# A change to a kernel

A Trainium2 kernel in Tile for eight cores. Each change is traced through the code before it is run; then its result is given, and at the end why.

## The inputs

From the reference program:

~~~python
kernel_name = 'mk_adaln_d1_jaxref_r8_0d29f3'
_drawn_inputs = setup_float32
def setup_float32(seed: int=0):
    np.random.seed(seed)
    _w = jnp.asarray
    def _L0_attn_setup():
        import jax, jax.numpy as jnp
        import numpy as np
        EPS = 1.1920929e-07
        def _rms(x):
            return x * jax.lax.rsqrt(jnp.mean(x * x, axis=-1, keepdims=True) + EPS)
        key = jax.random.key(0)
        k0, k1, k2, k3 = jax.random.split(key, 4)
        B, S, D, DFF = (4, 256, 256, 1024)
        x = jax.random.normal(k0, (B, S, D), dtype=jnp.float32)
        w_qkv = jax.random.normal(k1, (3 * D, D), dtype=jnp.float32) * 0.02
        w_swiglu = jax.random.normal(k2, (2 * DFF, D), dtype=jnp.float32) * 0.02
        w_out = jax.random.normal(k3, (D, DFF), dtype=jnp.float32) * 0.02
        return {'x': x, 'w_qkv': w_qkv, 'w_swiglu': w_swiglu, 'w_out': w_out}
    _L0_attn_in = _L0_attn_setup()
    def _L0_ffn_setup():
        import jax, jax.numpy as jnp
        import numpy as np
        DIM_IN = 256
        DIM_HIDDEN = 1024
        key = jax.random.key(0)
        k_x, k_g, k_u, k_d = jax.random.split(key, 4)
        s_in = 1.0 / np.sqrt(DIM_IN)
        s_hid = 1.0 / np.sqrt(DIM_HIDDEN)
        x = jax.random.normal(k_x, (4, 256, DIM_IN), dtype=jnp.float32)
        w_gate = jax.random.uniform(k_g, (DIM_HIDDEN, DIM_IN), jnp.float32, -s_in, s_in)
        w_up = jax.random.uniform(k_u, (DIM_HIDDEN, DIM_IN), jnp.float32, -s_in, s_in)
        w_down = jax.random.uniform(k_d, (DIM_IN, DIM_HIDDEN), jnp.float32, -s_hid, s_hid)
        return {'x': x, 'w_gate': w_gate, 'w_up': w_up, 'w_down': w_down}
    _L0_ffn_in = _L0_ffn_setup()
    _L0_c = _w((lambda *s: np.random.randn(*s).astype(np.float32) * 0.05)(1, 256))
    _L0_wmod = _w((lambda *s: np.random.randn(*s).astype(np.float32) * 0.05)(256, 6 * 256) * 256 ** (-0.5))
    _d = {'L0_attn_x': _L0_attn_in['x'], 'L0_attn_w_qkv': _L0_attn_in['w_qkv'], 'L0_attn_w_swiglu': _L0_attn_in['w_swiglu'], 'L0_attn_w_out': _L0_attn_in['w_out'], 'L0_ffn_w_gate': _L0_ffn_in['w_gate'], 'L0_ffn_w_up': _L0_ffn_in['w_up'], 'L0_ffn_w_down': _L0_ffn_in['w_down'], 'L0_c': _L0_c, 'L0_wmod': _L0_wmod}
    _x0 = _d['L0_attn_x']
    _d['L0_attn_x'] = jax.random.normal(jax.random.fold_in(jax.random.key(0), 1), (1, 2048, 256), dtype=_x0.dtype)
    del _x0
    return _d
def setup_float32(seed=0):
    import zlib
    import numpy as np
    out = dict(_drawn_inputs(seed))
    spreads = {}
    factors = {'L0_attn_w_qkv': 8.0,
     'L0_attn_w_swiglu': 8.0,
     'L0_attn_w_out': 8.0,
     'L0_ffn_w_gate': 8.0,
     'L0_ffn_w_up': 8.0,
     'L0_ffn_w_down': 8.0}
    for name, (base, spread) in spreads.items():
        noise = np.random.default_rng([zlib.crc32(name.encode()), seed]).standard_normal(out[name].shape)
        drawn = base * np.exp(spread * noise) if base else spread * noise
        out[name] = jnp.asarray(drawn.astype(out[name].dtype))
    for name, factor in factors.items():
        out[name] = (out[name] * factor).astype(out[name].dtype)
    return out
def setup_inputs():
    return {k: jnp.asarray(v).astype(jnp.bfloat16) for k, v in setup_float32(0).items()}
~~~

## The kernel

This version passes the check below.

~~~python
import concourse.bass as bass
from concourse import mybir
from concourse.libnrt import PhysicalAddress, logical_to_physical_core_id
from concourse.kernels.custom_comms.operand import get_peer_info
F32 = mybir.dt.float32
BF = mybir.dt.bfloat16
ALU = mybir.AluOpType
AF = mybir.ActivationFunctionType
ET = mybir.EngineType
CORES = 8
P = 128
D = 256
H = 1024
RMS_EPS = 1.1920929e-07
QK_SCALE = 4096.0
EPS2 = QK_SCALE * QK_SCALE * RMS_EPS
LN_EPS = 1e-05
GROUP = [list(range(CORES))]
ALL = ("core_a", "core_b", "hbm")
PIECES = ((0, 1, 8), (1, 1, 4), (1, 4, 8))
def input_shard_spec():
    return {
        "L0_attn_x": (None, ALL, None),
        "L0_attn_w_swiglu": (ALL, None),
        "L0_attn_w_out": (None, ALL),
        "L0_ffn_w_gate": (ALL, None),
        "L0_ffn_w_up": (ALL, None),
        "L0_ffn_w_down": (None, ALL),
    }
def _to_rank0(arm):
    base = arm.logical - arm.logical % CORES
    at = lambda r: PhysicalAddress.from_phys(
        logical_to_physical_core_id(base + r, arm.node_id_4) % 128, node_id=arm.node_id_4
    )
    return arm.logical % CORES, at
def kernel(tc, ins, outs):
    nc = tc.nc
    pe, act, dve, pool, sp = nc.tensor, nc.scalar, nc.vector, nc.gpsimd, nc.sync
    x_d = ins["L0_attn_x"]
    out = outs[0]
    with (
        tc.sbuf_pool(name="sb", bufs=1) as sb,
        tc.psum_pool(name="ps", bufs=1) as ps,
        tc.manual_schedule(engines={ET.PE, ET.Activation, ET.DVE}),
    ):
        def S(name, shape, dt=F32):
            return sb.tile(shape, dt, name=name)
        def B(i, name, shape, dt=F32):
            return ps.tile(list(shape), dt, name=name, tag=f"b{i}", bufs=1)
        x = S("x", [P, 2, D], BF)
        c_sb = S("c_sb", [P, 2], BF)
        wqkv = S("wqkv", [P, 6, D], BF)
        wqkv_v = ins["L0_attn_w_qkv"].rearrange("(c p) d -> p c d", p=P)
        wmod_v = ins["L0_wmod"].rearrange("(p k) (s c) -> p k s c", k=2, s=6)
        wmod_a = S("wmod_a", [P, 2, 2, D], BF)
        wmod_g = S("wmod_g", [P, 2, 2, D], BF)
        wmod_b = S("wmod_b", [P, 2, 2, D], BF)
        wsw = S("wsw", [P, 2, D], BF)
        wsh = S("wsh", [P, 4, D], BF)
        sp.dma_start(out=x[:], in_=x_d[0].rearrange("(t p) d -> p t d", p=P))
        act.dma_start(out=c_sb[:], in_=ins["L0_c"][0].rearrange("(p k) -> p k", k=2))
        act.preload_act_table_set("natural_log_exp_and_others")
        sp.dma_start(out=wqkv[:, 2:4], in_=wqkv_v[:, 2:4])
        sp.dma_start(out=wmod_a[:], in_=wmod_v[:, :, 0:2])
        sp.dma_start(out=wqkv[:, 4:6], in_=wqkv_v[:, 4:6])
        sp.dma_start(out=wsw[:], in_=ins["L0_attn_w_swiglu"].rearrange("(i p) d -> p i d", p=P))
        sp.dma_start(out=wqkv[:, 0:2], in_=wqkv_v[:, 0:2])
        sp.dma_start(out=wmod_g[:], in_=wmod_v[:, :, 2:6:3])
        sp.dma_start(out=wsh[:, 1, :], in_=ins["L0_ffn_w_gate"][:, :])
        sp.dma_start(out=wsh[:, 2, :], in_=ins["L0_ffn_w_up"][:, :])
        for i, w in ((0, "attn_w_out"), (3, "ffn_w_down")):
            sp.dma_start(
                out=wsh[:, i, :].rearrange("p (k f) -> p k f", k=2),
                in_=ins[f"L0_{w}"].rearrange("(k p) f -> p k f", k=2),
            )
        sp.dma_start(out=wmod_b[:], in_=wmod_v[:, :, 3:5])
        ones = S("ones", [P, P], BF)
        dve.memset(ones[:], 1.0)
        inv128 = S("inv128", [P, 2, P], BF)
        pool.memset(inv128[:], 1.0 / P)
        warm_rhs = S("warm_rhs", [P, 512], BF)
        dve.memset(warm_rhs[:], 0.0)
        ident = S("ident", [P, P], BF)
        pool.affine_select(
            out=ident[:], in_=ones[:], pattern=[[-1, P]], compare_op=ALU.is_equal, fill=0.0, base=0, channel_multiplier=1
        )
        eps_ln = S("eps_ln", [P, 1])
        dve.memset(eps_ln[:], LN_EPS)
        neg_half = S("neg_half", [P, 2])
        pool.memset(neg_half[:], -0.5)
        tri = S("tri", [P, P], BF)
        pool.affine_select(
            out=tri[:], in_=ones[:], pattern=[[1, P]], compare_op=ALU.is_ge, fill=0.0, base=0, channel_multiplier=-1
        )
        plus_a = S("plus_a", [P, 4])
        pool.memset(plus_a[:, 0:2], 0.0)
        pool.memset(plus_a[:, 2:4], 1.0)
        allt = [S(f"allt{i}", [P, CORES, 2]) for i in range(2)]
        ones8 = S("ones8", [P, CORES, CORES])
        pool.memset(ones8[:], 1.0)
        below = S("below", [P, CORES, CORES])
        pool.affine_select(
            out=below[:],
            in_=ones8[:],
            pattern=[[1, CORES], [-1, CORES]],
            compare_op=ALU.is_gt,
            fill=0.0,
            base=0,
            channel_multiplier=0,
        )
        cc_ = S("cc_", [P, 2])
        th = S("th", [P, 2])
        sc1 = S("sc1", [P, 2])
        sc2 = S("sc2", [P, 2])
        sc = S("sc", [P, 2], BF)
        pool.tensor_scalar(cc_[:], c_sb[:], -80.0, None, ALU.max)
        act.activation(th[:], cc_[:], AF.Exp, scale=-1.0)
        pid = pool.partition_id()
        before = S("before", [P, 1, CORES])
        pool.tensor_copy(before[:], below[:, bass.ds(pid, 1), :])
        warm_ps = B(6, "warm_ps", [P, 512])
        def warm(n, cols=512, dst=None):
            for _ in range(n):
                pe.matmul(
                    (warm_ps if dst is None else dst)[:, 0:cols],
                    lhsT=ones[:],
                    rhs=warm_rhs[:, 0:cols],
                    start=True,
                    stop=True,
                )
        def copy(eng, o, i, scale=1.0):
            if eng is dve:
                dve.tensor_copy(o, i)
            else:
                act.activation(o, i, AF.Copy, scale=scale)
        def mod_cols(m, w, sc):
            for i in range(4):
                for k in range(2):
                    pe.matmul(
                        m[:, i : i + 1],
                        lhsT=w[:, k, i // 2, (i % 2) * P : (i % 2 + 1) * P],
                        rhs=sc[:, k : k + 1],
                        start=k == 0,
                        stop=k == 1,
                    )
        warm(6)
        warm(1, 256)
        st = [S(f"st{t}", [P, 6]) for t in range(2)]
        mv = [S(f"mv{t}", [P, 2]) for t in range(2)]
        lnv = [S(f"lnv{t}", [P, 1]) for t in range(2)]
        rstd = [S(f"rstd{t}", [P, 1]) for t in range(2)]
        xn = [S(f"xn{t}", [P, D], BF) for t in range(2)]
        def xnorm(t):
            dve.tensor_scalar(xn[t][:], x[:, t, :], mv[t][:, 0:1], rstd[t][:], ALU.subtract, ALU.mult)
        dve.bn_stats(st[0][:], x[:, 0, :])
        dve.bn_aggr(mv[0][:], st[0][:])
        dve.bn_stats(st[1][:], x[:, 1, :])
        dve.tensor_scalar(sc1[:], th[:], 1.0, None, ALU.add)
        dve.bn_aggr(mv[1][:], st[1][:])
        dve.reciprocal(sc2[:], sc1[:])
        for t in range(2):
            act.activation(lnv[t][:], mv[t][:, 1:2], AF.Ln, bias=eps_ln[:])
            act.activation(rstd[t][:], lnv[t][:], AF.Exp, scale=-0.5)
        xnorm(0)
        dve.tensor_tensor(sc[:], sc2[:], c_sb[:], ALU.mult)
        xnorm(1)
        wqkvT = S("wqkvT", [P, 2, 3 * D], BF)
        def w_T(bank, c0):
            w_ps = B(bank, f"w_ps{c0}", [P, 2, 2, P], BF)
            for k in range(2):
                for c in range(2):
                    pe.transpose(w_ps[:, k, c, :], wqkv[:, c0 + c, k * P : (k + 1) * P], ident[:])
            return w_ps
        def wT_copy(eng, w_ps, c0, scale=1.0):
            copy(
                eng,
                wqkvT[:, :, c0 * P : (c0 + 2) * P],
                w_ps[:].rearrange("p k c m -> p k (c m)"),
                scale,
            )
        wk_ps = w_T(0, 2)
        wT_copy(act, wk_ps, 2, QK_SCALE)
        xT_ps = {(t, j): B(((4, 3), (2, 6))[t][j], f"xT_ps{t}{j}", [P, P], BF) for t in range(2) for j in range(2)}
        m_ps = B(7, "m_ps", [P, 4])
        mod_cols(m_ps, wmod_a, sc)
        for t, j in ((0, 1), (0, 0), (1, 0), (1, 1)):
            pe.transpose(xT_ps[t, j][:], xn[t][:, j * P : (j + 1) * P], ident[:])
        wv_ps = w_T(1, 4)
        mod_a = S("mod_a", [P, 4])
        dve.tensor_tensor(mod_a[:], m_ps[:], plus_a[:], ALU.add)
        hTs = {(t, j): S(f"hT{t}{j}", [P, P], BF) for t in range(2) for j in range(2)}
        hT = lambda t, j: hTs[t, j][:]
        for t, j in ((0, 1), (0, 0), (1, 0), (1, 1)):
            if j:
                act.activation(hT(t, j), xT_ps[t, j][:], AF.Identity, scale=mod_a[:, 3:4], bias=mod_a[:, 1:2])
            else:
                dve.tensor_scalar(hT(t, j), xT_ps[t, j][:], mod_a[:, 2:3], mod_a[:, 0:1], ALU.mult, ALU.add)
        wT_copy(dve, wv_ps, 4)
        sw = [S(f"sw{i}", [P, 2, P], BF) for i in range(2)]
        swall = [S(f"swall{i}", [P, CORES, 2, P], BF) for i in range(2)]
        woall = S("woall", [P, CORES, 2, P], BF)
        wall = S("wall", [P, CORES, 6, P], BF)
        recv = [S(f"recv{i}", [P, CORES, D], BF) for i in range(2)]
        cc_cm = tc.collective(
            replica_groups=GROUP,
            shared_outs=[allt[0][:], allt[1][:], swall[0][:], swall[1][:], woall[:], wall[:], recv[0][:], recv[1][:]],
            sems=6 + len(PIECES),
        )
        cc = cc_cm.__enter__()
        def sw_T(dst, i):
            for k in range(2):
                pe.transpose(dst[:, k, :], wsw[:, i, k * P : (k + 1) * P], ident[:])
        def sw_send(i, ps_):
            copy(dve, sw[i][:].rearrange("p c m -> p (c m)"), ps_.rearrange("p c m -> p (c m)"))
        def sw_broadcast(i):
            return cc.remote_dma_broadcast_einops(
                swall[i][:], sw[i][:], remote_sem=cc.sems[(2, 4)[i]], repeat="R p c f -> S p R c f"
            )
        kk = [B((4, 6)[t], f"kk{t}", [P, D]) for t in range(2)]
        vv = B(3, "vv", [P, 2, D])
        def proj(dst, t, lo):
            for j in range(2):
                pe.matmul(
                    dst,
                    lhsT=hT(t, j),
                    rhs=wqkvT[:, j, lo : lo + D],
                    start=j == 0,
                    stop=j == 1,
                )
        gram = [B((7, 5)[t], f"gram{t}", [P, P]) for t in range(2)]
        for t in range(2):
            proj(kk[t][:], t, D)
            for j in range(2):
                pe.matmul(gram[t][:], lhsT=hT(t, j), rhs=hT(t, j), start=j == 0, stop=j == 1)
        wq_ps = w_T(0, 0)
        sw_ps = B(2, "sw_ps", [P, 2, P], BF)
        sw_T(sw_ps, 0)
        proj(vv[:, 0, :], 0, 2 * D)
        mg_ps = B(5, "mg_ps", [P, 4])
        mod_cols(mg_ps, wmod_g, sc)
        gu_ps = B(7, "gu_ps", [P, 6, P], BF)
        for i in range(2):
            for k in range(2):
                pe.transpose(gu_ps[:, 2 * i + k, :], wsh[:, 1 + i, k * P : (k + 1) * P], ident[:])
        proj(vv[:, 1, :], 1, 2 * D)
        shf = S("shf", [P, 6, P], BF)
        msq2 = S("msq2", [P, 2])
        msq = [msq2[:, t : t + 1] for t in range(2)]
        r2 = S("r2", [P, 2])
        r = [r2[:, t : t + 1] for t in range(2)]
        lo_ = [S(f"lo{t}", [P, 1]) for t in range(2)]
        rk = [S(f"rk{t}", [P, 1]) for t in range(2)]
        scr = S("scr", [P, D], BF)
        scr2 = S("scr2", [P, P], BF)
        ss = [S(f"ss{t}", [P, 1]) for t in range(4)]
        for t in range(2):
            act.activation(scr[:], kk[t][:], AF.Square, accum_out=ss[t][:])
        for t in range(2):
            dve.tensor_tensor_reduce(
                out=scr2[:],
                in0=gram[t][:],
                in1=ident[:],
                scale=EPS2 / D,
                scalar=EPS2 * RMS_EPS,
                op0=ALU.mult,
                op1=ALU.add,
                accum_out=msq[t],
            )
            pool.tensor_tensor(r[t], msq[t], neg_half[:, 0:1], ALU.pow)
        def rms_scale(t, dst, ln, ssq):
            return (
                lambda: act.activation(ln[:], ssq[:], AF.Ln, scale=1.0 / D, bias=msq[t]),
                lambda: act.activation(dst[:], ln[:], AF.Exp, scale=-0.5),
            )
        def rms_scales(dst, ln, ssq):
            for step in range(2):
                for t in range(2):
                    rms_scale(t, dst[t], ln[t], ssq[t])[step]()
        rms_scales(rk, lo_, ss[0:2])
        tri_r = [S(f"tri_r{t}", [P, P], BF) for t in range(2)]
        def tri_r_(t):
            dve.tensor_scalar(tri_r[t][:], tri[:], r[t], EPS2**0.5, ALU.mult, ALU.mult)
        dve.tensor_scalar(
            wqkvT[:, :, 0:D].rearrange("p k (c m) -> p k c m", c=2), wq_ps[:], -QK_SCALE, None, ALU.mult
        )
        sw_send(0, sw_ps[:])
        inc_s = sw_broadcast(0)
        mg = S("mg", [P, 4])
        dve.tensor_copy(mg[:], mg_ps[:])
        tri_r_(0)
        def gu_copy(i):
            copy(
                dve,
                shf[:, 2 * i : 2 * i + 2].rearrange("p c m -> p (c m)"),
                gu_ps[:, 2 * i : 2 * i + 2].rearrange("p c m -> p (c m)"),
            )
        gu_copy(0)
        tri_r_(1)
        sgn = S("sgn", [P, 4])
        gabs = S("gabs", [P, 4])
        gate = S("gate", [P, 4])
        pool.tensor_scalar(sgn[:], mg[:], 0.0, -0.5, ALU.is_ge, ALU.add)
        pool.tensor_tensor(gabs[:], sgn[:], mg[:], ALU.mult)
        pool.tensor_scalar(gabs[:], gabs[:], 0.125, 4.0, ALU.max, ALU.mult)
        pool.tensor_tensor(gate[:], gabs[:], sgn[:], ALU.mult)
        dg = {0: S("dga", [P, 2, P], BF), 3: S("dgb", [P, 2, P], BF)}
        def diag(i, k):
            pool.tensor_scalar(dg[i][:, k, :], ident[:], gate[:, i // 3 * 2 + k : i // 3 * 2 + k + 1], None, ALU.mult)
        q_ps = [B((1, 2)[t], f"q_ps{t}", [P, D]) for t in range(2)]
        for t in range(2):
            proj(q_ps[t][:], t, 0)
        sw_T(gu_ps[:, 4:6], 1)
        vw = [S(f"vw{t}", [P, 2 * D], BF) for t in range(2)]
        tot = [S(f"tot{i}", [P, 2]) for i in range(2)]
        for t in range(2):
            act.activation(vw[t][:, D : 2 * D], kk[t][:], AF.Exp, scale=rk[t][:])
            dve.tensor_tensor(vw[t][:, 0:D], vv[:, t, :], vw[t][:, D : 2 * D], ALU.mult)
        t_ps = B(0, "t_ps", [P, 4])
        r_col = lambda t: tri_r[t][:, P - 1 : P]
        cw = B(4, "cw", [P, 2, 2 * P])
        ckv = B(5, "ckv", [P, 2, 2 * P])
        def cumsum(dst, lo, tris, row):
            for j in range(2):
                f = slice(lo + j * P, lo + (j + 1) * P)
                pe.matmul(dst[:, j, 0:P], lhsT=vw[0][:, f], rhs=tris[0], start=True, stop=True)
                pe.matmul(dst[:, j, P : 2 * P], lhsT=vw[0][:, f], rhs=row, start=True, stop=False)
                pe.matmul(dst[:, j, P : 2 * P], lhsT=vw[1][:, f], rhs=tris[1], start=False, stop=True)
        def sums(dst, lo, one_of):
            for j in range(2):
                f = slice(lo + j * P, lo + (j + 1) * P)
                for t in range(2):
                    pe.matmul(t_ps[:, dst + j : dst + j + 1], lhsT=vw[t][:, f], rhs=one_of(t), start=t == 0, stop=t == 1)
        def tot_send(i):
            dve.tensor_copy(tot[i][:], t_ps[:, 2 * i : 2 * i + 2])
            return cc.remote_dma_broadcast_einops(
                allt[i][:], tot[i][:], remote_sem=cc.sems[(0, 5)[i]], repeat="R p f -> S p R f"
            )
        sums(2, D, lambda t: ones[:, 0:1])
        inc1 = tot_send(1)
        cumsum(cw, D, (tri[:], tri[:]), ones[:])
        sums(0, 0, r_col)
        cumsum(ckv, 0, (tri_r[0][:], tri_r[1][:]), r_col(0).to_broadcast([P, P]))
        diag(0, 0)
        gu_copy(1)
        sw_send(1, gu_ps[:, 4:6])
        inc = tot_send(0)
        inc_s1 = sw_broadcast(1)
        diag(0, 1)
        diag(3, 0)
        diag(3, 1)
        cc.wait_inc(cc.sems[5], inc1, acquire=[allt[1][:]])
        cc.wait_inc(cc.sems[0], inc, acquire=[allt[0][:]])
        cc.wait_inc(cc.sems[2], inc_s, acquire=[swall[0][:]])
        cc.wait_inc(cc.sems[4], inc_s1, acquire=[swall[1][:]])
        e = S("e", [P, 2, D], BF)
        lq = [S(f"lq{t}", [P, 1]) for t in range(2)]
        rq = [S(f"rq{t}", [P, 1]) for t in range(2)]
        ope = {}
        def e_(t, j):
            c = slice(j * P, (j + 1) * P)
            act.activation(e[:, t, c], q_ps[t][:, c], AF.Exp, scale=rq[t][:])
        def sq(t):
            act.activation(scr[:], q_ps[t][:], AF.Square, accum_out=ss[2 + t][:])
        lr = [rms_scale(t, rq[t], lq[t], ss[2 + t]) for t in range(2)]
        sq(0)
        lr[0][0]()
        sq(1)
        lr[0][1]()
        lr[1][0]()
        e_(0, 0)
        lr[1][1]()
        e_(0, 1)
        e_(1, 0)
        e_(1, 1)
        def one_T(t, j):
            ope[t, j] = B(((0, 1), (6, 2))[t][j], f"ope{t}{j}", [P, P])
            pe.matmul(ope[t, j][:], lhsT=ones[:], rhs=inv128[:, 0, :], start=True, stop=False)
        def e_T(t, j):
            pe.matmul(ope[t, j][:], lhsT=e[:, t, j * P : (j + 1) * P], rhs=ident[:], start=False, stop=True)
        cwc = S("cwc", [P, 2, 2 * P])
        def sh_T(bank, i):
            sh_ps = B(bank, f"sh{i}", [P, 2, P])
            for k in range(2):
                pe.matmul(
                    sh_ps[:, k, :], lhsT=wsh[:, i, k * P : (k + 1) * P], rhs=dg[i][:, k, :], start=True, stop=True
                )
            return sh_ps
        sho = S("sho", [P, 2, P], BF)
        one_T(0, 0)
        mb_ps = B(7, "mb_ps", [P, 4])
        mod_cols(mb_ps, wmod_b, sc)
        sh0_ps = sh_T(3, 0)
        e_T(0, 0)
        one_T(0, 1)
        e_T(0, 1)
        one_T(1, 0)
        copy(dve, cwc[:].rearrange("p j t -> p (j t)"), cw[:].rearrange("p j t -> p (j t)"))
        mod_b = S("mod_b", [P, 4])
        den = S("den", [P, 2, 2 * P])
        lden = S("lden", [P, 2, 2 * P])
        rden = S("rden", [P, 2, 2 * P])
        yT = S("yT", [P, 2, 2 * P], BF)
        carry = [S(f"carry{i}", [P, 1]) for i in range(4)]
        parts = S("parts", [P, 4, CORES])
        def carries(i):
            dve.tensor_tensor_reduce(
                out=parts[:, i, :],
                in0=allt[i // 2][:, :, i % 2],
                in1=before[:, 0, :],
                scale=1.0,
                scalar=1e-06 if i >= 2 else 0.0,
                op0=ALU.mult,
                op1=ALU.add,
                accum_out=carry[i][:],
            )
        carries(2)
        carries(3)
        dve.tensor_tensor(mod_b[:], mb_ps[:], plus_a[:], ALU.add)
        copy(act, sho[:].rearrange("p c m -> p (c m)"), sh0_ps[:].rearrange("p c m -> p (c m)"))
        e_T(1, 0)
        one_T(1, 1)
        e_T(1, 1)
        inc_o = cc.remote_dma_broadcast_einops(woall[:], sho[:], remote_sem=cc.sems[3], repeat="R p c f -> S p R c f")
        o = {}
        def attn_x(t):
            o[t] = B((3, 7)[t], f"o{t}", [P, D])
            pe.matmul(o[t][:], lhsT=ident[:], rhs=x[:, t, :], start=True, stop=False)
            for j in range(2):
                pe.matmul(
                    o[t][:, j * P : (j + 1) * P],
                    lhsT=hT(t, j),
                    rhs=dg[0][:, j, :],
                    start=False,
                    stop=False,
                )
        attn_x(0)
        attn_x(1)
        sh3_ps = sh_T(6, 3)
        def den_(t):
            ts = slice(t * P, (t + 1) * P)
            for j in range(2):
                dve.scalar_tensor_tensor(
                    den[:, j, ts], cwc[:, j, ts], carry[2 + j][:], ope[t, j][:], ALU.add, ALU.mult
                )
        carries(0)
        den_(0)
        carries(1)
        den_(1)
        for j in range(2):
            act.activation(lden[:, j, 0:P], den[:, j, 0:P], AF.Ln)
        for j in range(2):
            act.activation(rden[:, j, 0:P], lden[:, j, 0:P], AF.Exp, scale=-1.0)
        act.activation(lden[:, :, P : 2 * P], den[:, :, P : 2 * P], AF.Ln)
        act.activation(rden[:, :, P : 2 * P], lden[:, :, P : 2 * P], AF.Exp, scale=-1.0)
        def y_(t):
            ts = slice(t * P, (t + 1) * P)
            for j in range(2):
                dve.scalar_tensor_tensor(
                    yT[:, j, ts], ckv[:, j, ts], carry[j][:], rden[:, j, ts], ALU.add, ALU.mult
                )
        y_(0)
        copy(dve, shf[:, 4:6].rearrange("p c m -> p (c m)"), sh3_ps[:].rearrange("p c m -> p (c m)"))
        inc_w = cc.remote_dma_broadcast_einops(wall[:], shf[:], remote_sem=cc.sems[1], repeat="R p c f -> S p R c f")
        y_(1)
        act.preload_act_table_set("silu_and_others")
        def mm_T(dst, wT, lo, n, inT, t):
            for c in range(n):
                for k in range(2):
                    pe.matmul(
                        dst[:, c, :], lhsT=wT(lo + c, k), rhs=inT[:, k, t * P : (t + 1) * P], start=k == 0, stop=k == 1
                    )
        def gate_half(bank, lo, hi, t, inT, gW, pieces=1):
            g_ps = B(bank, "g_ps", [P, hi - lo, P])
            mm_T(g_ps, gW, lo, hi - lo, inT, t)
            s = sb.tile([P, 4, P], BF, name="s", tag="s", bufs=4)
            n = (hi - lo) // pieces
            for i in range(0, hi - lo, n):
                act.activation(s[:, i : i + n, :], g_ps[:, i : i + n, :], AF.Silu)
            return s
        def up_half(a, bank, lo, hi, t, inT, uW, s):
            u_ps = B(bank, "u_ps", [P, hi - lo, P])
            mm_T(u_ps, uW, lo, hi - lo, inT, t)
            def mult(pieces=1, of=None):
                n = (hi - lo) // pieces
                for i in range(0, hi - lo, n) if of is None else (of,):
                    dve.tensor_tensor(a[:, lo + i : lo + i + n, :], u_ps[:, i : i + n, :], s[:, i : i + n, :], ALU.mult)
            return mult
        def up_gate(a, lo, hi, t, banks, inT, gW, uW, late=False, pieces=1):
            s = gate_half(banks[0], lo, hi, t, inT, gW, pieces)
            mult = up_half(a, banks[1], lo, hi, t, inT, uW, s)
            if late:
                return mult
            mult(pieces)
        def up_gate1(a, gu, lo, t, inT, gW, uW):
            mm_T(gu[:, 0, 1:2], gW, lo + 1, 1, inT, t)
            mm_T(gu[:, 1], uW, lo, 2, inT, t)
            s = sb.tile([P, 4, P], BF, name="s", tag="s", bufs=4)
            act.activation(s[:, 0:2, :], gu[:, 0], AF.Silu)
            dve.tensor_tensor(a[:, lo : lo + 2, :], gu[:, 1], s[:, 0:2, :], ALU.mult)
        sg_w = lambda ch, k: swall[ch // 4][:, 4 + ch % 4, k, :]
        su_w = lambda ch, k: swall[ch // 4][:, ch % 4, k, :]
        fg_w = lambda ch, k: wall[:, ch, k, :]
        fu_w = lambda ch, k: wall[:, ch, 2 + k, :]
        A, Z = (0, 1), (2, 6)
        h2T = S("h2T", [P, 2, 2 * P], BF)
        a = [S(f"a{t}", [P, 8, P], BF) for t in range(2)]
        b = [S(f"b{t}", [P, 8, P], BF) for t in range(2)]
        res = [recv[0][:, 0, :], S("res1", [P, D], BF)[:]]
        x2 = [S(f"x2_{t}", [P, D]) for t in range(2)]
        xc = [S(f"xc_{t}", [P, D], BF) for t in range(2)]
        dr = [S(f"dr_{t}", [P, P], BF) for t in range(2)]
        d = {}
        def attn_mm(t, lo, hi):
            for ch in range(lo, hi):
                pe.matmul(
                    o[t][:],
                    lhsT=a[t][:, ch, :],
                    rhs=woall[:, ch % 4 * 2 + ch // 4, :, :].rearrange("p k f -> p (k f)"),
                    start=False,
                    stop=ch == 7,
                )
        def ln2_stats(t):
            st2 = S(f"st2_{t}", [P, 6])
            mv2 = S(f"mv2_{t}", [P, 2])
            dve.bn_stats(st2[:], o[t][:])
            dve.bn_aggr(mv2[:], st2[:])
            ve = S(f"ve_{t}", [P, 1])
            dve.tensor_scalar(ve[:], mv2[:, 1:2], LN_EPS, None, ALU.add)
            rs = S(f"rs_{t}", [P, 1])
            pool.tensor_tensor(rs[:], ve[:], neg_half[:, 0:1], ALU.pow)
            nm = S(f"nm_{t}", [P, 1])
            dve.tensor_scalar(nm[:], mv2[:, 0:1], -1.0, None, ALU.mult)
            return nm, rs
        def ln2_center(t, nm, rs):
            act.activation(xc[t][:], o[t][:], AF.Identity, bias=nm[:])
        def ln2_norm(t, nm, rs):
            dve.tensor_scalar(dr[t][:], ident[:], rs[:], None, ALU.mult)
        x2_ps = {}
        def ln2_T(t, step):
            for j in range(2):
                if step == 0:
                    x2_ps[j] = B((6, 5)[j], f"x2_ps{t}{j}", [P, P])
                    pe.matmul(
                        x2_ps[j][:], lhsT=xc[t][:, j * P : (j + 1) * P], rhs=dr[t][:], start=True, stop=True
                    )
                    continue
                dst = h2T[:, j, t * P : (t + 1) * P]
                if j:
                    dve.tensor_scalar(dst, x2_ps[j][:], mod_b[:, 3:4], mod_b[:, 1:2], ALU.mult, ALU.add)
                else:
                    act.activation(dst, x2_ps[j][:], AF.Identity, scale=mod_b[:, 2:3], bias=mod_b[:, 0:1])
        def ffn_mm(t, lo, hi):
            if lo == 0:
                one = B((3, 7)[t], f"d{t}", [P, D])
                n = 96
                d[t] = [(one[:, 0:n], 0, n), (B(0, "d1b", [P, D - n])[:], n, D)] if t else [(one[:], 0, D)]
            for dst, c0, c1 in d[t]:
                for ch in range(lo, hi):
                    pe.matmul(
                        dst,
                        lhsT=b[t][:, ch, :],
                        rhs=wall[:, ch, 4:6, :].rearrange("p k f -> p (k f)")[:, c0:c1],
                        start=ch == 0,
                        stop=ch == 7,
                    )
        def result(t):
            for dst, c0, c1 in d[t]:
                dve.tensor_tensor(res[t][:, c0:c1], dst, x2[t][:, c0:c1], ALU.add)
        g00_ps = B(0, "g_ps", [P, 4, P])
        u00_ps = B(1, "u_ps", [P, 4, P])
        gu = [B(i, "gu", [P, 2, 2, P]) for i in (2, 4)]
        for k in range(2):
            for dst, w in ((g00_ps[:, 0], sg_w(0, k)), (u00_ps[:, 0], su_w(0, k)), (gu[0][:, 0, 0], sg_w(4, k)), (gu[1][:, 0, 0], sg_w(6, k))):
                pe.matmul(dst, lhsT=w, rhs=yT[:, k, 0:P], start=k == 0, stop=k == 1)
        mm_T(u00_ps[:, 1:4], su_w, 1, 3, yT, 0)
        mm_T(g00_ps[:, 1:4], sg_w, 1, 3, yT, 0)
        s00 = sb.tile([P, 4, P], BF, name="s", tag="s", bufs=4)
        u00 = S("u00", [P, 4, P], BF)
        for i in (0, 2):
            copy(dve, u00[:, i : i + 2, :], u00_ps[:, i : i + 2, :])
        for i in (0, 2):
            act.activation(s00[:, i : i + 2, :], g00_ps[:, i : i + 2, :], AF.Silu)
            dve.tensor_tensor(a[0][:, i : i + 2, :], u00[:, i : i + 2, :], s00[:, i : i + 2, :], ALU.mult)
            up_gate1(a[0], gu[i // 2], 4 + i, 0, yT, sg_w, su_w)
        g10_ps = B(6, "g_ps", [P, 4, P])
        u10_ps = B(5, "u_ps", [P, 4, P])
        s10 = sb.tile([P, 4, P], BF, name="s", tag="s", bufs=4)
        def s10_up(lo):
            mm_T(u10_ps[:, lo : lo + 2], su_w, lo, 2, yT, 1)
        def s10_gate(lo):
            mm_T(g10_ps[:, lo : lo + 2], sg_w, lo, 2, yT, 1)
            act.activation(s10[:, lo : lo + 2, :], g10_ps[:, lo : lo + 2, :], AF.Silu)
        def s10_mult(lo):
            c = slice(lo, lo + 2)
            dve.tensor_tensor(a[1][:, c, :], u10_ps[:, c, :], s10[:, c, :], ALU.mult)
        s10_gate(0)
        s10_up(0)
        s10_mult(0)
        cc.wait_inc(cc.sems[3], inc_o, acquire=[woall[:]])
        attn_mm(0, 0, 2)
        attn_mm(0, 4, 6)
        attn_mm(0, 2, 4)
        attn_mm(0, 6, 8)
        l0 = ln2_stats(0)
        s10_gate(2)
        s11 = gate_half(A[0], 4, 6, 1, yT, sg_w)
        s10_up(2)
        s10_mult(2)
        m11 = up_half(a[1], A[1], 4, 6, 1, yT, su_w, s11)
        m11(2, of=0)
        ln2_center(0, *l0)
        ln2_norm(0, *l0)
        m11(2, of=1)
        up_gate(a[1], 6, 8, 1, (2, 4), yT, sg_w, su_w)
        copy(act, x2[0][:], o[0][:])
        attn_mm(1, 0, 3)
        ln2_T(0, 0)
        attn_mm(1, 3, 4)
        attn_mm(1, 4, 6)
        attn_mm(1, 6, 8)
        ln2_T(0, 1)
        l1 = ln2_stats(1)
        cc.wait_inc(cc.sems[1], inc_w, acquire=[wall[:]])
        f00 = up_gate(b[0], 0, 4, 0, Z, h2T, fg_w, fu_w, late=True)
        ln2_center(1, *l1)
        f00()
        ln2_norm(1, *l1)
        up_gate(b[0], 4, 6, 0, A, h2T, fg_w, fu_w)
        up_gate(b[0], 6, 8, 0, (4, 2), h2T, fg_w, fu_w)
        copy(act, x2[1][:], o[1][:])
        ffn_mm(0, 0, 2)
        ln2_T(1, 0)
        ffn_mm(0, 2, 6)
        ffn_mm(0, 6, 8)
        ln2_T(1, 1)
        result(0)
        up_gate(b[1], 0, 4, 1, A, h2T, fg_w, fu_w)
        s = gate_half(2, 4, 6, 1, h2T, fg_w)
        m4 = up_half(b[1], 6, 4, 5, 1, h2T, fu_w, s)
        s1 = gate_half(4, 6, 8, 1, h2T, fg_w)
        m5 = up_half(b[1], 5, 5, 6, 1, h2T, fu_w, s[:, 1:2, :])
        m6 = up_half(b[1], 3, 6, 8, 1, h2T, fu_w, s1)
        m4()
        m5()
        m6()
        ffn_mm(1, 0, 4)
        ffn_mm(1, 4, 6)
        ffn_mm(1, 6, 8)
        result(1)
        out_v = out[0].rearrange("(r t p) d -> t p r d", t=2, p=P)
        act.dma_start(out=out_v[1, :, 0, :], in_=res[1])
        for arm in tc.SwitchCoreId([ET.Pool, ET.SP], n=128):
            rank, at = _to_rank0(arm)
            if rank:
                peer = get_peer_info(arm.pa, at(0))
                for i, (t, lo, hi) in enumerate(PIECES):
                    if lo <= rank < hi:
                        cc.remote_dma(
                            recv[t][:, rank, :],
                            res[t],
                            remote_sem=cc.sems[6 + i],
                            pid=peer.peer_pid,
                            routing_id=peer.peer_routing_id,
                            dma_engine_mask=peer.peer_dma_mask,
                        )
            else:
                for i, (t, lo, hi) in enumerate(PIECES):
                    n = sum(get_peer_info(at(q), arm.pa).peer_dma_mask.bit_count() for q in range(lo, hi))
                    cc.wait_inc(cc.sems[6 + i], n, acquire=[recv[t][:, lo:hi]])
                    first = t if lo == 1 else lo
                    sp.dma_start(out=out_v[t, :, first:hi, :], in_=recv[t][:, first:hi])
        sp.keepalive_nop([sp.lower_ap(ap) for ap in (allt[0][:], allt[1][:], swall[0][:], swall[1][:], wall[:], woall[:], recv[1][:, 1:CORES, :])])
        sp.clobber_nop([sp.lower_ap(ap) for ap in (tot[0][:], tot[1][:], sw[0][:], sw[1][:], shf[:], sho[:], *res)])
        cc_cm.__exit__(None, None, None)
~~~

## The check

Each version is built for the chip and then run in the instruction-level simulator with its race detector on. The run must end, and the outputs must be finite and agree with the reference within bounds. A version can fail by a data race, a semaphore race, a deadlock, NaN or inf, wrong values, a read of memory that it has not written, or a refusal by the build. The simulator fills memory that was never written with NaN and refuses most reads of bytes that still belong to an earlier tile. Tile gives a tile its slot at its first write; tiles of one tag take their slots in the order in which the code first writes them, while other ready work may be reordered; a deadlock over slots is found when the kernel is built. The race detector takes semaphore waits and drains, with what follows from them, as order. Queue order serves between TensorE's matmuls and transposes, except in the row-tile case below; on another engine it does not order a compute instruction's write after an earlier compute instruction's read, whatever the distance. It also counts as data races, when nothing orders them, two engines on one PSUM bank and 32-partition quadrant, reads included; two matmuls from different row tiles of one tiling mode into one bank and quadrant; and two Pool instructions in which different Q7 cores both read or both write the same 16 partitions, the cores being counted from each operand's start partition. A wait on an engine's compute instruction covers its earlier compute instructions. Most reads of SBUF or PSUM bytes last written under another tensor's name are refused, padding included.

## Change 1, to the kernel above

~~~diff
--- before.py
+++ after.py
@@ -199,12 +199,12 @@
         sw = [S(f"sw{i}", [P, 2, P], BF) for i in range(2)]
         swall = [S(f"swall{i}", [P, CORES, 2, P], BF) for i in range(2)]
         woall = S("woall", [P, CORES, 2, P], BF)
-        wall = S("wall", [P, CORES, 6, P], BF)
+        wall = [S(f"wall{i}", [P, CORES, 2, P], BF) for i in range(3)]
         recv = [S(f"recv{i}", [P, CORES, D], BF) for i in range(2)]
         cc_cm = tc.collective(
             replica_groups=GROUP,
-            shared_outs=[allt[0][:], allt[1][:], swall[0][:], swall[1][:], woall[:], wall[:], recv[0][:], recv[1][:]],
-            sems=6 + len(PIECES),
+            shared_outs=[allt[0][:], allt[1][:], swall[0][:], swall[1][:], woall[:], *(w[:] for w in wall), recv[0][:], recv[1][:]],
+            sems=8 + len(PIECES),
         )
         cc = cc_cm.__enter__()
         def sw_T(dst, i):
@@ -243,7 +243,12 @@
             for k in range(2):
                 pe.transpose(gu_ps[:, 2 * i + k, :], wsh[:, 1 + i, k * P : (k + 1) * P], ident[:])
         proj(vv[:, 1, :], 1, 2 * D)
-        shf = S("shf", [P, 6, P], BF)
+        shf = [S(f"shf{i}", [P, 2, P], BF) for i in range(3)]
+        inc_w = {}
+        def w_broadcast(i):
+            inc_w[i] = cc.remote_dma_broadcast_einops(
+                wall[i][:], shf[i][:], remote_sem=cc.sems[(1, 6, 7)[i]], repeat="R p c f -> S p R c f"
+            )
         msq2 = S("msq2", [P, 2])
         msq = [msq2[:, t : t + 1] for t in range(2)]
         r2 = S("r2", [P, 2])
@@ -291,7 +296,7 @@
         def gu_copy(i):
             copy(
                 dve,
-                shf[:, 2 * i : 2 * i + 2].rearrange("p c m -> p (c m)"),
+                shf[i][:].rearrange("p c m -> p (c m)"),
                 gu_ps[:, 2 * i : 2 * i + 2].rearrange("p c m -> p (c m)"),
             )
         gu_copy(0)
@@ -345,6 +350,7 @@
         sw_send(1, gu_ps[:, 4:6])
         inc = tot_send(0)
         inc_s1 = sw_broadcast(1)
+        w_broadcast(0)
         diag(0, 1)
         diag(3, 0)
         diag(3, 1)
@@ -356,9 +362,8 @@
         lq = [S(f"lq{t}", [P, 1]) for t in range(2)]
         rq = [S(f"rq{t}", [P, 1]) for t in range(2)]
         ope = {}
-        def e_(t, j):
-            c = slice(j * P, (j + 1) * P)
-            act.activation(e[:, t, c], q_ps[t][:, c], AF.Exp, scale=rq[t][:])
+        def e_(t, lo, hi):
+            act.activation(e[:, t, lo:hi], q_ps[t][:, lo:hi], AF.Exp, scale=rq[t][:])
         def sq(t):
             act.activation(scr[:], q_ps[t][:], AF.Square, accum_out=ss[2 + t][:])
         lr = [rms_scale(t, rq[t], lq[t], ss[2 + t]) for t in range(2)]
@@ -367,33 +372,38 @@
         sq(1)
         lr[0][1]()
         lr[1][0]()
-        e_(0, 0)
+        e_(0, 0, P)
         lr[1][1]()
-        e_(0, 1)
-        e_(1, 0)
-        e_(1, 1)
-        def one_T(t, j):
-            ope[t, j] = B(((0, 1), (6, 2))[t][j], f"ope{t}{j}", [P, P])
-            pe.matmul(ope[t, j][:], lhsT=ones[:], rhs=inv128[:, 0, :], start=True, stop=False)
-        def e_T(t, j):
-            pe.matmul(ope[t, j][:], lhsT=e[:, t, j * P : (j + 1) * P], rhs=ident[:], start=False, stop=True)
+        e_(0, P, D)
+        e_(1, 0, D)
+        def one_T(t, j, n=1):
+            one = B((((0, 1), (6,))[t])[j], f"ope{t}{j}", [P, n, P])
+            pe.matmul(one[:], lhsT=ones[:], rhs=inv128[:, 0:n], start=True, stop=False)
+            for i in range(n):
+                ope[t, j + i] = one[:, i]
+        def e_T(t, j, last=True):
+            pe.matmul(ope[t, j], lhsT=e[:, t, j * P : (j + 1) * P], rhs=ident[:], start=False, stop=last)
         cwc = S("cwc", [P, 2, 2 * P])
-        def sh_T(bank, i):
-            sh_ps = B(bank, f"sh{i}", [P, 2, P])
+        sh_ps = B(3, "sh_ps", [P, 2, 2, P])
+        def sh_T(i):
             for k in range(2):
                 pe.matmul(
-                    sh_ps[:, k, :], lhsT=wsh[:, i, k * P : (k + 1) * P], rhs=dg[i][:, k, :], start=True, stop=True
+                    sh_ps[:, i // 3, k, :],
+                    lhsT=wsh[:, i, k * P : (k + 1) * P],
+                    rhs=dg[i][:, k, :],
+                    start=True,
+                    stop=True,
                 )
-            return sh_ps
+        def sh_copy(dst, i):
+            copy(dve, dst[:].rearrange("p c m -> p (c m)"), sh_ps[:, i // 3].rearrange("p c m -> p (c m)"))
         sho = S("sho", [P, 2, P], BF)
         one_T(0, 0)
         mb_ps = B(7, "mb_ps", [P, 4])
         mod_cols(mb_ps, wmod_b, sc)
-        sh0_ps = sh_T(3, 0)
         e_T(0, 0)
         one_T(0, 1)
         e_T(0, 1)
-        one_T(1, 0)
+        one_T(1, 0, 2)
         copy(dve, cwc[:].rearrange("p j t -> p (j t)"), cw[:].rearrange("p j t -> p (j t)"))
         mod_b = S("mod_b", [P, 4])
         den = S("den", [P, 2, 2 * P])
@@ -416,14 +426,12 @@
         carries(2)
         carries(3)
         dve.tensor_tensor(mod_b[:], mb_ps[:], plus_a[:], ALU.add)
-        copy(act, sho[:].rearrange("p c m -> p (c m)"), sh0_ps[:].rearrange("p c m -> p (c m)"))
-        e_T(1, 0)
-        one_T(1, 1)
+        e_T(1, 0, False)
         e_T(1, 1)
-        inc_o = cc.remote_dma_broadcast_einops(woall[:], sho[:], remote_sem=cc.sems[3], repeat="R p c f -> S p R c f")
+        sh_T(0)
         o = {}
         def attn_x(t):
-            o[t] = B((3, 7)[t], f"o{t}", [P, D])
+            o[t] = B((6, 7)[t], f"o{t}", [P, D])
             pe.matmul(o[t][:], lhsT=ident[:], rhs=x[:, t, :], start=True, stop=False)
             for j in range(2):
                 pe.matmul(
@@ -433,16 +441,17 @@
                     start=False,
                     stop=False,
                 )
+        attn_x(1)
+        sh_T(3)
         attn_x(0)
-        attn_x(1)
-        sh3_ps = sh_T(6, 3)
         def den_(t):
             ts = slice(t * P, (t + 1) * P)
             for j in range(2):
+                if t == 0 and j:
+                    carries(0)
                 dve.scalar_tensor_tensor(
-                    den[:, j, ts], cwc[:, j, ts], carry[2 + j][:], ope[t, j][:], ALU.add, ALU.mult
+                    den[:, j, ts], cwc[:, j, ts], carry[2 + j][:], ope[t, j], ALU.add, ALU.mult
                 )
-        carries(0)
         den_(0)
         carries(1)
         den_(1)
@@ -459,8 +468,11 @@
                     yT[:, j, ts], ckv[:, j, ts], carry[j][:], rden[:, j, ts], ALU.add, ALU.mult
                 )
         y_(0)
-        copy(dve, shf[:, 4:6].rearrange("p c m -> p (c m)"), sh3_ps[:].rearrange("p c m -> p (c m)"))
-        inc_w = cc.remote_dma_broadcast_einops(wall[:], shf[:], remote_sem=cc.sems[1], repeat="R p c f -> S p R c f")
+        sh_copy(sho, 0)
+        inc_o = cc.remote_dma_broadcast_einops(woall[:], sho[:], remote_sem=cc.sems[3], repeat="R p c f -> S p R c f")
+        w_broadcast(1)
+        sh_copy(shf[2], 3)
+        w_broadcast(2)
         y_(1)
         act.preload_act_table_set("silu_and_others")
         def mm_T(dst, wT, lo, n, inT, t):
@@ -499,9 +511,9 @@
             dve.tensor_tensor(a[:, lo : lo + 2, :], gu[:, 1], s[:, 0:2, :], ALU.mult)
         sg_w = lambda ch, k: swall[ch // 4][:, 4 + ch % 4, k, :]
         su_w = lambda ch, k: swall[ch // 4][:, ch % 4, k, :]
-        fg_w = lambda ch, k: wall[:, ch, k, :]
-        fu_w = lambda ch, k: wall[:, ch, 2 + k, :]
-        A, Z = (0, 1), (2, 6)
+        fg_w = lambda ch, k: wall[0][:, ch, k, :]
+        fu_w = lambda ch, k: wall[1][:, ch, k, :]
+        A, Z = (0, 1), (2, 3)
         h2T = S("h2T", [P, 2, 2 * P], BF)
         a = [S(f"a{t}", [P, 8, P], BF) for t in range(2)]
         b = [S(f"b{t}", [P, 8, P], BF) for t in range(2)]
@@ -539,7 +551,7 @@
         def ln2_T(t, step):
             for j in range(2):
                 if step == 0:
-                    x2_ps[j] = B((6, 5)[j], f"x2_ps{t}{j}", [P, P])
+                    x2_ps[j] = B((3, 5)[j], f"x2_ps{t}{j}", [P, P])
                     pe.matmul(
                         x2_ps[j][:], lhsT=xc[t][:, j * P : (j + 1) * P], rhs=dr[t][:], start=True, stop=True
                     )
@@ -551,7 +563,7 @@
                     act.activation(dst, x2_ps[j][:], AF.Identity, scale=mod_b[:, 2:3], bias=mod_b[:, 0:1])
         def ffn_mm(t, lo, hi):
             if lo == 0:
-                one = B((3, 7)[t], f"d{t}", [P, D])
+                one = B((6, 7)[t], f"d{t}", [P, D])
                 n = 96
                 d[t] = [(one[:, 0:n], 0, n), (B(0, "d1b", [P, D - n])[:], n, D)] if t else [(one[:], 0, D)]
             for dst, c0, c1 in d[t]:
@@ -559,7 +571,7 @@
                     pe.matmul(
                         dst,
                         lhsT=b[t][:, ch, :],
-                        rhs=wall[:, ch, 4:6, :].rearrange("p k f -> p (k f)")[:, c0:c1],
+                        rhs=wall[2][:, ch].rearrange("p k f -> p (k f)")[:, c0:c1],
                         start=ch == 0,
                         stop=ch == 7,
                     )
@@ -582,7 +594,7 @@
             act.activation(s00[:, i : i + 2, :], g00_ps[:, i : i + 2, :], AF.Silu)
             dve.tensor_tensor(a[0][:, i : i + 2, :], u00[:, i : i + 2, :], s00[:, i : i + 2, :], ALU.mult)
             up_gate1(a[0], gu[i // 2], 4 + i, 0, yT, sg_w, su_w)
-        g10_ps = B(6, "g_ps", [P, 4, P])
+        g10_ps = B(3, "g_ps", [P, 4, P])
         u10_ps = B(5, "u_ps", [P, 4, P])
         s10 = sb.tile([P, 4, P], BF, name="s", tag="s", bufs=4)
         def s10_up(lo):
@@ -620,7 +632,8 @@
         attn_mm(1, 6, 8)
         ln2_T(0, 1)
         l1 = ln2_stats(1)
-        cc.wait_inc(cc.sems[1], inc_w, acquire=[wall[:]])
+        for i in range(3):
+            cc.wait_inc(cc.sems[(1, 6, 7)[i]], inc_w[i], acquire=[wall[i][:]])
         f00 = up_gate(b[0], 0, 4, 0, Z, h2T, fg_w, fu_w, late=True)
         ln2_center(1, *l1)
         f00()
@@ -636,10 +649,10 @@
         result(0)
         up_gate(b[1], 0, 4, 1, A, h2T, fg_w, fu_w)
         s = gate_half(2, 4, 6, 1, h2T, fg_w)
-        m4 = up_half(b[1], 6, 4, 5, 1, h2T, fu_w, s)
+        m4 = up_half(b[1], 3, 4, 5, 1, h2T, fu_w, s)
         s1 = gate_half(4, 6, 8, 1, h2T, fg_w)
         m5 = up_half(b[1], 5, 5, 6, 1, h2T, fu_w, s[:, 1:2, :])
-        m6 = up_half(b[1], 3, 6, 8, 1, h2T, fu_w, s1)
+        m6 = up_half(b[1], 6, 6, 8, 1, h2T, fu_w, s1)
         m4()
         m5()
         m6()
@@ -658,7 +671,7 @@
                         cc.remote_dma(
                             recv[t][:, rank, :],
                             res[t],
-                            remote_sem=cc.sems[6 + i],
+                            remote_sem=cc.sems[8 + i],
                             pid=peer.peer_pid,
                             routing_id=peer.peer_routing_id,
                             dma_engine_mask=peer.peer_dma_mask,
@@ -666,9 +679,9 @@
             else:
                 for i, (t, lo, hi) in enumerate(PIECES):
                     n = sum(get_peer_info(at(q), arm.pa).peer_dma_mask.bit_count() for q in range(lo, hi))
-                    cc.wait_inc(cc.sems[6 + i], n, acquire=[recv[t][:, lo:hi]])
+                    cc.wait_inc(cc.sems[8 + i], n, acquire=[recv[t][:, lo:hi]])
                     first = t if lo == 1 else lo
                     sp.dma_start(out=out_v[t, :, first:hi, :], in_=recv[t][:, first:hi])
-        sp.keepalive_nop([sp.lower_ap(ap) for ap in (allt[0][:], allt[1][:], swall[0][:], swall[1][:], wall[:], woall[:], recv[1][:, 1:CORES, :])])
-        sp.clobber_nop([sp.lower_ap(ap) for ap in (tot[0][:], tot[1][:], sw[0][:], sw[1][:], shf[:], sho[:], *res)])
+        sp.keepalive_nop([sp.lower_ap(ap) for ap in (allt[0][:], allt[1][:], swall[0][:], swall[1][:], *(w[:] for w in wall), woall[:], recv[1][:, 1:CORES, :])])
+        sp.clobber_nop([sp.lower_ap(ap) for ap in (tot[0][:], tot[1][:], sw[0][:], sw[1][:], *(w[:] for w in shf), sho[:], *res)])
         cc_cm.__exit__(None, None, None)
~~~

### Trace

1. Hunks in diff order.
   - `wall` becomes three tiles `[P, CORES, 2, P]`; `shared_outs` lists them; `sems=8 + len(PIECES)`, which is 11.
   - `shf` becomes three tiles; `w_broadcast(i)` uses semaphores (1, 6, 7).
   - `gu_copy` writes `shf[i]`; `w_broadcast(0)` is issued after `sw_broadcast(1)`.
   - `e_` takes column bounds; `e_(1, 0, D)` is one activation.
   - `one_T` takes `n`; row tile 1 gets one `[P, 2, P]` tile in b6, and b2 is no longer used for it. `e_T` takes `last`.
   - `sh_ps` is one `[P, 2, 2, P]` tile in b3; `sh_copy` runs on DVE. The ACT copy of `sho` goes.
   - `o[0]` moves from b3 to b6; `attn_x(1)` and `sh_T(3)` precede `attn_x(0)`.
   - `carries(0)` moves between the two halves of `den_(0)`; the `sho` broadcast moves after `y_(0)`, then `w_broadcast(1)` and `w_broadcast(2)`.
   - `fg_w`, `fu_w` and the `ffn_mm` operand index the new tiles; `Z = (2, 3)`; `x2_ps` j=0, `g10_ps` and `m4` go to b3; `d0` and `m6` go to b6.
   - Three waits replace one; the result pieces use semaphores 8 to 10; the closing lists are updated.

2. Semaphore indices. The broadcasts use 0, 5 (totals), 2, 4 (swiglu), 3 (`woall`), 1, 6, 7 (`wall`). Pieces use `cc.sems[8 + i]`, i = 0..2, so 8, 9, 10. Eleven exist, none is shared, and both sender and receiver arms carry the 8.

3. Does each weight land where it is read? `gu_ps[:, 0:2]` is the transpose of `wsh[:, 1]`, the gate, into `shf[0]` and `wall[0]`; `fg_w` reads `wall[0][:, ch, k, :]`. `gu_ps[:, 2:4]` is up, into `shf[1]`, `wall[1]`, `fu_w`. `sh_ps[:, 1]` is from `wsh[:, 3]`, the down weight scaled by `dg[3]`, into `shf[2]`, `wall[2]`. `wall[2][:, ch]` is `[P, 2, P]`, flattened to 256 columns as the old slice 4:6 was. The old offsets 0, 2 and 4 map one to one.

4. Is any `shf[i]` sent before it is written, or changed in flight? `gu_copy(0)` precedes the broadcast by a long way; `gu_copy(1)` is before `tot_send(0)`, while `w_broadcast(1)` comes after `y_(0)`; `sh_copy(shf[2], 3)` comes just before `w_broadcast(2)`. Nothing writes a `shf` tile a second time, and `clobber_nop` names all three. Each broadcast has its own semaphore and its own `inc_w[i]`, and `acquire=[wall[i][:]]` precedes `f00`, the first reader.

5. The wide `ope` tile. `one_T(1, 0, 2)` multiplies `ones` by `inv128[:, 0:2]`, 256 columns; `inv128` is `[P, 2, P]` and `pool.memset(inv128[:], ...)` fills it all. Output is 256 fp32, 1 KiB, within a bank. `start=True` clears the bank's bits and sets them on all 256 columns. `e_T(1, 0, False)` then adds on columns 0–127 and `e_T(1, 1)` on 128–255, both with `start=False`. With two separate `start` matmuls the second would have cleared the first's bits; here there is only one.

6. Columns 0–127 of that tile never get a `stop=True`. Is the read of them harmed? The Trainium skill's PSUM page states that `last_mm` behaves as no flag and that a synchronised read of a partial sum is allowed. `den_(1)` comes after both `e_T` calls, and a same-bank pair within one tensor is ordered by Tile. The values are complete.

7. Bank 6 from there: `warm_ps`, `xT_ps11`, `kk1`, `ope10`, `o0`, `d0`, `m6`'s `u_ps`. `attn_x(0)` is written in code before `den_(1)`, the last reader of `ope10`. Does PE stalling on that form a cycle? `den_(1)` on DVE needs `cwc`, `carry[2]`, `carry[3]` and the `e_T` products; the PE work behind them is all earlier on PE. DVE work ahead of it is `den_(0)`, `carries(0)`, `carries(1)` and `mod_b`; none needs `attn_x(0)`. The release follows all accessors, and `o0` waits for it. No cycle.

8. Could `sh_copy` be caught in that stall? `sh_copy(sho, 0)` needs `sh_T(0)`, and bank tracking also ties it to `sh_T(3)`. PE order is `sh_T(0)`, `attn_x(1)`, `sh_T(3)`, `attn_x(0)`; both precede the stalled one. `attn_x(1)` takes b7 after `mb_ps`, whose reader `mod_b` stands before the `den_` calls. `sh_T(3)` needs `dg[3]`, Pool work queued before the early waits. This is what the swapped order secures.

9. `sh_ps` is 2·2·128·4 = 2048 bytes, one whole bank. Its predecessor in b3 is `vv`, read by the DVE products into `vw` long before. Each of the four matmuls opens and closes on its own columns, so a later `start` clears bits only over data that is already final. PE write against DVE read is ordered, since both copies follow `sh_T(3)` in code.

10. Bank 3 onward: `g10_ps`, `x2_ps00`, `u_ps` of `f00`, `x2_ps10`, `u_ps` of `m4`. `g10_ps` waits for `sh_copy(shf[2], 3)`, which DVE reaches after `y_(0)` and before `y_(1)`; PE needs `y_(1)` for it anyway. `x2_ps00` at `ln2_T(0, 0)` follows the Silu of `s10_gate(2)`. `f00`'s up matmul follows the ACT read in `ln2_T(0, 1)`. `ln2_T(1, 0)` needs `dr[1]`, written after `f00()` in DVE order. `m4` follows the ACT read in `ln2_T(1, 1)`. Each earlier reader sits ahead on its queue.

11. Is `o0` disturbed between `attn_x(0)` and its last read? No b6 tile stands between: the former `sh3`, `g10_ps`, `x2_ps` and `Z` uses all moved to 3. `d0` follows `copy(act, x2[0][:], o[0][:])`. `m6` in b6 follows `result(0)`, DVE's last read of `d0`; `m4`, `m5` and `m6` multiply afterwards. Bank 2 goes from `q_ps1` straight to `gu`, after `e_(1, 0, D)`.

12. Cross-core progress. The `sho` broadcast is now later, needing `y_(0)`, which needs `allt` and thus only earlier sends from every core. The wait on semaphore 3 comes after it in code, and the waits on 1, 6, 7 after all three sends. No core waits for something that a peer sends only after a wait on this core's later work. `w_broadcast(0)` arrives early, but `wall[0]` has no other writer.

13. `carries(0)` inside `den_(0)` writes `parts[:, 0]` and `carry[0]`, both first read in `y_(0)`. `before` and `allt[0]` are ready as before. Operands: `ope[t, j]` is one PSUM input to DVE, `den` is in SBUF. SBUF totals do not grow.

14. Forecast: no fault was found. The riskiest new access is `o[0]` taking b6 behind the unread `ope10`, closed by `den_(1)` depending, on PE, only on work that stands before `attn_x(0)`. A smaller doubt is the half group without `stop`. A pass is expected.

Verdict before the run: it passes the check (chance of passing: 88 in 100).

### Result

The version passed the check.

## Why change 1 passed

A near version deadlocked:

~~~text
concourse.bass_interp.DeadlockException: Deadlock detected!
Tile x2_ps10_678 (needed by I-679, InstMatmult from kernel.py::555) is waiting for a slot of tag 'b6' of pool 'ps' (bufs=1); all of that tag's slots are held by d0_675.
If the tiles on a line above must be live at the same time, raise bufs= for their tag or give some of them another tag.
Core 0, ins I-681, InstMatmult from kernel.py::555 deadlocked waiting for instruction I-679, InstMatmult from kernel.py::555 to start in instruction I-681
Core 0, ins I-682, InstMatmult from kernel.py::571 deadlocked waiting for instruction I-681, InstMatmult from kernel.py::555 to start in instruction I-682
[cut]
~~~

From that version to this one:

~~~diff
--- before.py
+++ after.py
@@ -552,5 +552,5 @@
             for j in range(2):
                 if step == 0:
-                    x2_ps[j] = B((6, 5)[j], f"x2_ps{t}{j}", [P, P])
+                    x2_ps[j] = B((3, 5)[j], f"x2_ps{t}{j}", [P, P])
                     pe.matmul(
                         x2_ps[j][:], lhsT=xc[t][:, j * P : (j + 1) * P], rhs=dr[t][:], start=True, stop=True
~~~

The place that could most easily have broken is the bank for `x2_ps[j] = B((3, 5)[j], ...)`, because this change moves `d0` to b6 with `one = B((6, 7)[t], f"d{t}", [P, D])`.

The PE order there is `ffn_mm(0, 0, 2)`, `ln2_T(1, 0)`, `ffn_mm(0, 2, 6)`, `ffn_mm(0, 6, 8)`. The first call opens `d0`; its last PE write is in the last call, and `result(0)` reads it after that. Under `(6, 5)`, `x2_ps10` asks for b6 while `d0` holds it, and the matmuls that would finish `d0` stand behind it on PE.

The near version's message names exactly this: `x2_ps10_678` waits for 'b6', "held by d0_675". I-681 waits for I-679, and I-682, an `ffn_mm` matmul, waits for I-681. The rule is that one slot per tag is freed only after all accessors. The single slot comes from `bufs=1` in the code and its holder from the message; that the release waits for every accessor is how Tile frees a slot.

With b3, the tile before `x2_ps10` is the `u_ps` of `f00`. Its only reader, `f00()`, is on DVE before `ln2_norm(1, *l1)`, whose `dr[1]` the matmul needs anyway. In the kernel before the change, `d0` was in b3 and `x2_ps10` in b6, so the two were apart there as well.

On a chip. No chip run of this version is shown, and a pass in the simulator leaves that open.

The trace in hindsight. The forecast was right. Step 10 decided it: it follows b3 through `x2_ps00`, the `u_ps` of `f00`, `x2_ps10` and `m4`, each with its reader ahead. Step 11 adds that `x2_ps` left b6, but tests this only for `o0`, not for `d0` held open across `ln2_T(1, 0)`. Step 14 accordingly names `o[0]` behind `ope10` as riskiest; the near run shows the `d0` span was the sharper one.

Step 13 is false in "`parts[:, 0]` and `carry[0]`, both first read in `y_(0)`": `y_` reads `carry[j]`, and no printed line reads `parts`.

Step 8 overstates in "This is what the swapped order secures": `den_(1)`, which ends the stall of `attn_x(0)`, stands before `sh_copy(sho, 0)` on DVE, so `sh_copy` could not be caught in a cycle with `attn_x(0)` ahead of `sh_T(3)` either.

The pass settles, for the simulator, the doubts about the half group without `stop` and about `o0` behind `ope10`.

To carry over. When PSUM tiles trade banks under one-slot tags, list for each bank every tile first written while an accumulation there is still open on PE. A tile that must start between two matmul pieces of that accumulation needs another bank.
